# A change to a kernel

A Trainium2 kernel in Tile for eight cores. Each change is traced through the code before it is run; then its result is given, and at the end why.

## The inputs

From the reference program:

~~~python
kernel_name = 'mk_seq_postln_d2_jaxref_r8_9a316b'
~~~

The reference program's inputs, by name, type and shape, before any split over the cores:

~~~text
L0_attn_x: bfloat16 [16, 256, 128]
L0_attn_q_w: bfloat16 [16, 64, 128]
L0_attn_q_b: bfloat16 [16, 1, 64]
L0_attn_k_w: bfloat16 [16, 64, 128]
L0_attn_k_b: bfloat16 [16, 1, 64]
L0_attn_v_w: bfloat16 [16, 64, 128]
L0_attn_v_b: bfloat16 [16, 1, 64]
L0_attn_l_w: bfloat16 [128, 1024]
L0_attn_l_b: bfloat16 [1, 128]
L0_ffn_gate_w: bfloat16 [64, 128]
L0_ffn_gate_bias: bfloat16 [64]
L0_ffn_Wg: bfloat16 [64, 88, 128]
L0_ffn_Wu: bfloat16 [64, 88, 128]
L0_ffn_Wd: bfloat16 [64, 128, 88]
L0_ffn_Sg: bfloat16 [176, 128]
L0_ffn_Su: bfloat16 [176, 128]
L0_ffn_Sd: bfloat16 [128, 176]
L1_attn_wq: bfloat16 [128, 128]
L1_attn_bq: bfloat16 [128]
L1_attn_wk: bfloat16 [128, 128]
L1_attn_bk: bfloat16 [128]
L1_attn_wv: bfloat16 [128, 128]
L1_attn_bv: bfloat16 [128]
L1_attn_wo: bfloat16 [128, 128]
L1_attn_bo: bfloat16 [128]
L1_attn_rot_cos: bfloat16 [512, 4]
L1_attn_rot_sin: bfloat16 [512, 4]
L1_ffn_CB: bfloat16 [128, 128]
L1_ffn_SCB: bfloat16 [128]
L1_ffn_bias: bfloat16 [128]
~~~

## The kernel

This version passes the check below.

~~~python
import contextlib
import numpy as np
import ml_dtypes
import concourse.bass as bass
from concourse import mybir
BF = mybir.dt.bfloat16
F32 = mybir.dt.float32
AF = mybir.ActivationFunctionType
OP = mybir.AluOpType
AX = mybir.AxisListType
def input_shard_spec():
    return {"L0_attn_x": (("core_a", "core_b", "hbm"), None, None)}
def _consts():
    ident = np.eye(128, dtype=np.float32)
    sel = np.zeros((128, 4, 128), np.float32)
    for eg in range(4):
        for p in range(128):
            sel[eg * 16 + p // 8, eg, p] = 1.0
    p = np.arange(128)
    kmask = np.zeros((128, 64), np.float32)
    kmask[:] = (((p % 32) // 8)[:, None] == (np.arange(64) // 16)[None, :])
    vmask = np.zeros((128, 32), np.float32)
    vmask[:] = (((p % 64) // 16)[:, None] == (np.arange(32) // 8)[None, :])
    rep8 = (np.arange(128)[None, :] % 8 == p[:, None]).astype(np.float32)
    return np.concatenate([ident, sel.reshape(128, 512), kmask, vmask, rep8], axis=1)
def kernel(tc, ins, outs):
    nc = tc.nc
    out = outs[0]
    PE, DVE, ACT, POOL, SP = nc.tensor, nc.vector, nc.scalar, nc.gpsimd, nc.sync
    cst_d = nc.inline_tensor(_consts().astype(ml_dtypes.bfloat16), name="cst_bf")
    id32_d = nc.inline_tensor(np.eye(128, dtype=np.float32), name="cst_id32")
    with (
        tc.sbuf_pool(name="w", bufs=1) as W,
        tc.sbuf_pool(name="work", bufs=2) as S,
        tc.psum_pool(name="ps", bufs=4) as PS,
        tc.psum_pool(name="pm", bufs=2) as PM,
        tc.psum_pool(name="pacc", bufs=2) as PA,
        contextlib.ExitStack() as stack,
        tc.manual_schedule(),
    ):
        def wt(shape, name, d=BF):
            return W.tile(shape, d, name=name)
        def mm(name="mm", d=F32):
            return PM.tile([128, 2048 // (4 if d == F32 else 2)], d, name=name, tag="mm")
        def sb(name="s"):
            return PS.tile([128, 512], F32, name=name, tag="s")
        l0 = contextlib.ExitStack()
        W0 = l0.enter_context(tc.sbuf_pool(name="l0", bufs=1))
        def w0(shape, name, d=BF):
            return W0.tile(shape, d, name=name)
        x_d = ins["L0_attn_x"]
        xT = w0([128, 512], "xT")
        wkT = w0([128, 1024], "wkT")
        wqT = w0([128, 1024], "wqT")
        wvT = w0([128, 1024], "wvT")
        kb = wt([128, 8], "kb")
        vb = w0([128, 1024], "vb")
        cst = wt([128, 128 + 512 + 64 + 32 + 128], "cst")
        ident = cst[:, 0:128]
        sel = cst[:, 128:640].rearrange("p (g q) -> p g q", g=4)
        kmask = cst[:, 640:704]
        vmask = cst[:, 704:736]
        rep8 = cst[:, 736:864]
        id32 = wt([128, 128], "id32", F32)
        xtok = wt([128, 4, 128], "xtok")
        def hpd(k):
            return ins[k][:, :, :].rearrange("h p d -> (h p) d")
        def bload(eng, key, n, name, pool=None):
            t = (pool or wt)([128, n], name)
            eng.dma_start(out=t[:], in_=ins[key][:, :].flatten().partition_broadcast(128)
                          if len(ins[key].shape) == 2 else ins[key][:].partition_broadcast(128))
            return t
        wdn = [wt([128, 16, 88], f"wdn{g}") for g in range(4)]
        lwT = w0([128, 8, 128], "lwT")
        gwT = wt([128, 64], "gwT")
        sgT = wt([128, 176], "sgT")
        suT = wt([128, 176], "suT")
        wgT = [wt([128, 128, 11], f"wgT{g}") for g in range(4)]
        wuT = [wt([128, 128, 11], f"wuT{g}") for g in range(4)]
        sdn = wt([128, 176], "sdn")
        def load_wdn(g):
            SP.dma_start(out=wdn[g][:], in_=ins["L0_ffn_Wd"][g * 16:(g + 1) * 16].rearrange("e h i -> h e i"))
        POOL.dma_start(out=kb[:], in_=ins["L0_attn_k_b"][:, :, :].flatten().rearrange("(a q) -> q a", q=128))
        mhalf = wt([128, 2], "mhalf", F32)
        POOL.memset(mhalf[:], -0.5)
        SP.dma_start_transpose(xT[:], x_d[:, :, :].rearrange("b s d -> (b s) d"))
        SP.dma_start_transpose(wkT[:], hpd("L0_attn_k_w"))
        SP.dma_start_transpose(wqT[:], hpd("L0_attn_q_w"))
        SP.dma_start_transpose(wvT[:], hpd("L0_attn_v_w"))
        SP.dma_start(out=vb[:], in_=ins["L0_attn_v_b"][:, :, :].flatten().partition_broadcast(128))
        POOL.dma_start(
            out=xtok[:].rearrange("p (b i) d -> p b (i d)", b=2),
            in_=x_d[:, :, :].rearrange("b (p i) d -> p b (i d)", i=2))
        lb = bload(POOL, "L0_attn_l_b", 128, "lb")
        POOL.dma_start(out=id32[:], in_=id32_d[:, :])
        gb = bload(POOL, "L0_ffn_gate_bias", 64, "gb")
        SP.dma_start(out=cst[:], in_=cst_d[:, :])
        load_wdn(0)
        SP.dma_start_transpose(lwT[:], ins["L0_attn_l_w"][:, :])
        SP.dma_start_transpose(gwT[:], ins["L0_ffn_gate_w"][:, :])
        SP.dma_start_transpose(sgT[:], ins["L0_ffn_Sg"][:, :])
        SP.dma_start_transpose(suT[:], ins["L0_ffn_Su"][:, :])
        SP.dma_start(out=sdn[:], in_=ins["L0_ffn_Sd"][:, :])
        for g in range(4):
            SP.dma_start_transpose(wgT[g][:].rearrange("d p a -> d (p a)"),
                                   ins["L0_ffn_Wg"][g * 16:(g + 1) * 16].rearrange("e i d -> (e i) d"))
            SP.dma_start_transpose(wuT[g][:].rearrange("d p a -> d (p a)"),
                                   ins["L0_ffn_Wu"][g * 16:(g + 1) * 16].rearrange("e i d -> (e i) d"))
            if g < 3:
                load_wdn(g + 1)
        sq = {}
        for k in ("wk", "wq", "wv", "wo"):
            sq[k] = wt([128, 128], k + "T1")
            SP.dma_start_transpose(sq[k][:], ins["L1_attn_" + k][:, :])
        cbT0 = wt([128, 128], "cbT0")
        SP.dma_start_transpose(cbT0[:], ins["L1_ffn_CB"][:, :])
        xr = wt([128, 4, 128], "xr", F32)
        POOL.tensor_tensor(xr[:], xtok[:], lb[:].unsqueeze(1).to_broadcast([128, 4, 128]), op=OP.add)
        dmy = wt([128, 1], "dmy", F32)
        wdT = [wt([128, 11, 128], f"wdT{g}") for g in range(4)]
        sdT = wt([128, 2, 128], "sdT")
        def prep_wd(k):
            tp = mm("wdp", BF)
            if k == 6:
                for s in range(2):
                    PE.transpose(tp[:88, s * 128:(s + 1) * 128], sdn[:, s * 88:(s + 1) * 88], ident)
                DVE.tensor_copy(sdT[:88].rearrange("p s h -> p (s h)"), tp[:88, :256])
                return
            idx = list(range(k * 8, min(k * 8 + 8, 44)))
            for n, t in enumerate(idx):
                g, a = divmod(t, 11)
                PE.transpose(tp[:, n * 128:(n + 1) * 128],
                             wdn[g][:].rearrange("h e i -> h (e i)")[:, a:1408:11], ident)
            n0 = 0
            while n0 < len(idx):
                g, a = divmod(idx[n0], 11)
                n1 = n0
                while n1 < len(idx) and idx[n1] // 11 == g:
                    n1 += 1
                DVE.tensor_copy(wdT[g][:, a:a + n1 - n0, :],
                                tp[:, n0 * 128:n1 * 128].rearrange("p (a h) -> p a h", h=128))
                n0 = n1
        P1 = {}
        def load_l1():
            P1["bo"] = bload(SP, "L1_attn_bo", 128, "bo")
            P1["scb"] = bload(SP, "L1_ffn_SCB", 128, "scb")
            P1["fb"] = bload(SP, "L1_ffn_bias", 128, "fb")
            bvr = P1["bvr"] = wt([128, 64], "bvr")
            r8 = P1["r8"] = wt([8, 34], "r8")
            SP.dma_start(out=r8[:, 0:16], in_=ins["L1_attn_bq"][:].rearrange("(c d) -> d c", d=8))
            SP.dma_start(out=r8[:, 16:32], in_=ins["L1_attn_bk"][:].rearrange("(c d) -> d c", d=8))
            for two in range(2):
                SP.dma_start(out=r8[two:8:2, 32:33], in_=ins["L1_attn_rot_cos"][256].unsqueeze(1))
                SP.dma_start(out=r8[two:8:2, 33:34], in_=ins["L1_attn_rot_sin"][256].unsqueeze(1))
            for half in range(2):
                SP.dma_start(
                    out=bvr[half * 64:(half + 1) * 64, :].rearrange("p (j d) -> p j d", d=8),
                    in_=ins["L1_attn_bv"][:].rearrange("(j c d) -> c j d", c=2, d=8)[half].partition_broadcast(64))
            csd = P1["csd"] = wt([128, 8], "csd")
            SP.dma_start(out=csd[:, 0:4], in_=ins["L1_attn_rot_cos"][256].partition_broadcast(128))
            SP.dma_start(out=csd[:, 4:8], in_=ins["L1_attn_rot_sin"][256].partition_broadcast(128))
        load_l1()
        wks = wt([128, 16, 4, 8], "wks")
        wqs = wt([128, 16, 4, 8], "wqs")
        MB = wt([128, 16, 64], "MB")
        cbT = wt([128, 128], "cbT")
        r8s = wt([128, 34], "r8s", F32)
        bqr = r8s[:, 0:16]
        def prep_l1():
            sq2 = wt([128, 8], "sq2", F32)
            csd = P1["csd"]
            POOL.tensor_tensor(sq2[:], csd[:], csd[:], op=OP.mult)
            c2 = wt([128, 4], "c2", F32)
            POOL.tensor_tensor(c2[:], sq2[:, 0:4], sq2[:, 4:8], op=OP.add)
            kscale = wt([128, 4], "kscale", F32)
            POOL.tensor_scalar(kscale[:], c2[:], float(1.0 / np.sqrt(8.0)), None, op0=OP.mult)
            wk_sc = wt([128, 128], "wk_sc")
            POOL.tensor_tensor(
                wk_sc[:].rearrange("m (c k two) -> m c k two", c=16, two=2),
                sq["wk"][:].rearrange("m (c k two) -> m c k two", c=16, two=2),
                kscale[:].unsqueeze(1).unsqueeze(3).to_broadcast([128, 16, 4, 2]), op=OP.mult)
            POOL.tensor_copy(wks[:], wk_sc[:].rearrange("m (c d) -> m c d", d=8).unsqueeze(2).to_broadcast([128, 16, 4, 8]))
            POOL.tensor_copy(wqs[:], sq["wq"][:].rearrange("m (c d) -> m c d", d=8).unsqueeze(2).to_broadcast([128, 16, 4, 8]))
            r8p = mm("r8p")
            PE.matmul(r8p[:, :34], rep8[:8], P1["r8"][:], start=True, stop=True)
            DVE.tensor_copy(r8s[:], r8p[:, :34])
            cq2 = wt([128, 2], "cq2", F32)
            POOL.tensor_tensor(cq2[:], r8s[:, 32:34], r8s[:, 32:34], op=OP.mult)
            krow = wt([128, 1], "krow", F32)
            POOL.tensor_tensor(krow[:], cq2[:, 0:1], cq2[:, 1:2], op=OP.add)
            bks = wt([128, 16], "bks", F32)
            POOL.tensor_scalar(bks[:], r8s[:, 16:32], krow[:], float(1.0 / np.sqrt(8.0)), op0=OP.mult, op1=OP.mult)
            POOL.tensor_tensor(MB[:], kmask.unsqueeze(1).to_broadcast([128, 16, 64]),
                               bks[:].unsqueeze(2).to_broadcast([128, 16, 64]), op=OP.mult)
            sc127 = wt([128, 128], "sc127", F32)
            POOL.tensor_scalar(sc127[:], P1["scb"][:], 1.0 / 127.0, None, op0=OP.mult)
            POOL.tensor_tensor(cbT[:], cbT0[:], sc127[:], op=OP.mult)
        def layernorm(zp, res, y):
            z = S.tile([128, 2, 128], F32, name="z")
            DVE.tensor_tensor(z[:], zp, res, op=OP.add)
            st = S.tile([128, 2, 6], F32, name="st")
            mv = S.tile([128, 2, 2], F32, name="mv")
            for i in range(2):
                DVE.bn_stats(st[:, i, :], z[:, i, :])
            for i in range(2):
                DVE.bn_aggr(mv[:, i, :], st[:, i, :])
            ve = S.tile([128, 2], F32, name="ve")
            POOL.tensor_scalar(ve[:], mv[:, :, 1], 1e-5, None, op0=OP.add)
            rs = S.tile([128, 2], F32, name="rs")
            POOL.tensor_tensor(rs[:], ve[:], mhalf[:], op=OP.pow)
            for i in range(2):
                DVE.tensor_scalar(y[:, i, :], z[:, i, :], mv[:, i, 0:1], rs[:, i:i + 1],
                                  op0=OP.subtract, op1=OP.mult)
        V = w0([128, 4, 1024], "V")
        qT = w0([128, 8, 512], "qT")
        kT = w0([128, 8, 512], "kT")
        den0 = wt([128, 2, 8, 2, 2], "den0", F32)
        rden0 = wt([128, 2, 8, 2, 2], "rden0", F32)
        ctxT = w0([128, 8, 512], "ctxT")
        x1 = wt([128, 4, 128], "x1", F32)
        x1T = wt([128, 512], "x1T")
        x1Tl = wt([128, 512], "x1Tl")
        def proj_qk(hp):
            kp = mm()
            PE.matmul(kp[:], wkT[:, hp * 128:(hp + 1) * 128], xT[:], start=True, stop=True)
            DVE.tensor_scalar(kT[:, hp, :], kp[:], kb[:, hp:hp + 1], None, op0=OP.add)
            qp = mm()
            PE.matmul(qp[:], wqT[:, hp * 128:(hp + 1) * 128], xT[:], start=True, stop=True)
            if hp < 2 or hp % 2:
                ACT.activation(qT[:, hp, :], qp[:], AF.Copy)
            else:
                DVE.tensor_copy(qT[:, hp, :], qp[:])
        def proj_v(tt, half):
            vp = mm()
            PE.matmul(vp[:], xT[:, tt * 128:(tt + 1) * 128], wvT[:, half * 512:(half + 1) * 512], start=True, stop=True)
            DVE.tensor_tensor(V[:, tt, half * 512:(half + 1) * 512], vp[:], vb[:, half * 512:(half + 1) * 512], op=OP.add)
        def scores(b, hp):
            E = W0.tile([128, 2, 2, 256], BF, name="E", bufs=6)
            sps = [sb("s0"), sb("s1")]
            for kt in range(2):
                for hl in range(2):
                    r = slice(hl * 64, hl * 64 + 64)
                    c0 = b * 256 + kt * 128
                    PE.matmul(sps[hl][:, kt * 256:(kt + 1) * 256], kT[r, hp, c0:c0 + 128],
                              qT[r, hp, b * 256:(b + 1) * 256], start=True, stop=True)
            for hl in range(2):
                for kt in range(2):
                    ACT.activation(E[:, hl, kt, :], sps[hl][:, kt * 256:(kt + 1) * 256], AF.Exp,
                                   scale=0.125, accum_out=den0[:, b, hp, kt, hl:hl + 1])
            return E
        cps = {}
        def scale_v(b, hp):
            DVE.reciprocal(rden0[:, b, hp], den0[:, b, hp])
            vs = W0.tile([128, 2, 2, 64], BF, name="vs", bufs=5)
            POOL.tensor_tensor(
                vs[:], V[:, 2 * b:2 * b + 2, hp * 128:(hp + 1) * 128].rearrange("p k (h e) -> p k h e", h=2),
                rden0[:, b, hp].unsqueeze(3).to_broadcast([128, 2, 2, 64]), op=OP.mult)
            return vs
        def ctx(b, hp, E, vs):
            if hp % 2 == 0:
                cps[b] = PA.tile([128, 512], F32, name="cp", tag="acc")
            cp = cps[b]
            for kt in range(2):
                for hl in range(2):
                    PE.matmul(cp[hl * 64:hl * 64 + 64, (hp % 2) * 256:(hp % 2) * 256 + 256], vs[:, kt, hl, :],
                              E[:, hl, kt, :], start=(kt == 0), stop=(kt == 1))
            if hp % 2 == 1:
                DVE.tensor_copy(ctxT[:, hp - 1:hp + 1, b * 256:(b + 1) * 256],
                                cp[:].rearrange("p (h q) -> p h q", h=2))
        def oproj(b):
            yp = mm("yp")
            for i in range(2):
                for hp in range(8):
                    PE.matmul(yp[:, i * 128:(i + 1) * 128], ctxT[:, hp, b * 256 + i:(b + 1) * 256:2], lwT[:, hp, :],
                              start=(hp == 0), stop=(hp == 7))
            layernorm(yp[:, :256].rearrange("p (i d) -> p i d", i=2), xr[:, 2 * b:2 * b + 2, :], x1[:, 2 * b:2 * b + 2, :])
        def x1_t(b):
            tp = mm("tp")
            for i in range(2):
                PE.transpose(tp[:, i * 128:(i + 1) * 128], x1[:, 2 * b + i, :], id32[:])
            cs = slice(b * 256, (b + 1) * 256)
            ACT.activation(x1T[:, cs], tp[:, :256], AF.Copy)
            DVE.tensor_tensor(x1Tl[:, cs], tp[:, :256], x1T[:, cs], op=OP.subtract)
        def half_tile(n, b):
            R, wg, wu, _ = weights(n)
            gu = sb("gu")
            cs = slice(b * 256, (b + 1) * 256)
            PE.matmul(gu[:R, 0:256], wg, x1T[:, cs], start=True, stop=True)
            PE.matmul(gu[:R, 256:512], wu, x1T[:, cs], start=True, stop=True)
            if b == 0:
                live[n] = (S.tile([128, 512], BF, name="A0", bufs=HALF), S.tile([128, 512], BF, name="U0", bufs=HALF))
            A, U = live[n]
            ACT.activation(A[:R, cs], gu[:R, 0:256], AF.Silu)
            ACT.activation(U[:R, cs], gu[:R, 256:512], AF.Copy)
        tiles = [("s", s) for s in range(2)] + [(g, a) for g in range(4) for a in range(11)]
        NT, EARLY, HALF = len(tiles), 14, 8
        live = {}
        def weights(n):
            g, a = tiles[n]
            if g == "s":
                return 88, sgT[:, a * 88:(a + 1) * 88], suT[:, a * 88:(a + 1) * 88], sdT[:88, a, :]
            return 128, wgT[g][:, :, a], wuT[g][:, :, a], wdT[g][:, a, :]
        steps = [(b, hp) for b in range(2) for hp in range(8)]
        extra = {0: [lambda: proj_v(0, 0), lambda: proj_v(1, 0)],
                 2: [lambda: proj_v(0, 1)], 3: [lambda: proj_v(1, 1)],
                 5: [lambda: proj_v(2, 0)], 6: [lambda: proj_v(3, 0)], 7: [lambda: prep_wd(0)],
                 8: [lambda: proj_v(2, 1), lambda: proj_v(3, 1)], 9: [lambda: prep_wd(1)], 10: [lambda: prep_wd(2)],
                 11: [lambda: prep_wd(3), lambda: prep_wd(6)],
                 12: [lambda: oproj(0)], 13: [lambda: prep_wd(4)], 14: [lambda: x1_t(0), lambda: prep_wd(5)]}
        proj_qk(0)
        proj_qk(1)
        pend, pend2 = [], []
        for n, (b, hp) in enumerate(steps):
            pend.append((b, hp, scores(b, hp)))
            if b == 0 and hp + 2 < 8:
                proj_qk(hp + 2)
            if len(pend) > 1:
                pb, ph, E = pend.pop(0)
                pend2.append((pb, ph, E, scale_v(pb, ph)))
            for f in extra.get(n, []):
                f()
            if len(pend2) > 2:
                ctx(*pend2.pop(0))
        pb, ph, E = pend.pop(0)
        pend2.append((pb, ph, E, scale_v(pb, ph)))
        half_tile(0, 0)
        half_tile(1, 0)
        ctx(*pend2.pop(0))
        half_tile(2, 0)
        ctx(*pend2.pop(0))
        half_tile(3, 0)
        ctx(*pend2.pop(0))
        half_tile(4, 0)
        oproj(1)
        for n in range(5, HALF):
            half_tile(n, 0)
        x1_t(1)
        lg = mm("lg")
        for tt in range(4):
            cs = slice(tt * 128, (tt + 1) * 128)
            PE.matmul(lg[:, tt * 64:(tt + 1) * 64], x1T[:, cs], gwT[:], start=True, stop=False)
            PE.matmul(lg[:, tt * 64:(tt + 1) * 64], x1Tl[:, cs], gwT[:], start=False, stop=True)
        th = wt([128, 256], "th", F32)
        ACT.activation(th[:], lg[:, :256], AF.Tanh, scale=0.5)
        sc = wt([128, 4, 64], "sc", F32)
        DVE.tensor_scalar(sc[:].rearrange("p a e -> p (a e)"), th[:], 0.5, 0.5, op0=OP.mult, op1=OP.add)
        scc = wt([128, 4, 64], "scc", F32)
        DVE.tensor_tensor(scc[:], sc[:], gb[:].unsqueeze(1).to_broadcast([128, 4, 64]), op=OP.add)
        g3 = scc[:].rearrange("p a (g e) -> p (a g) e", e=8)
        hi = wt([128, 32, 4], "hi", F32)
        lo = wt([128, 32, 4], "lo", F32)
        DVE.tensor_tensor(hi[:], g3[:, :, 0:4], g3[:, :, 4:8], op=OP.max)
        DVE.tensor_tensor(lo[:], g3[:, :, 0:4], g3[:, :, 4:8], op=OP.min)
        for n in (2, 1):
            nh = wt([128, 32, n], f"hi{n}", F32)
            nl = wt([128, 32, n], f"lo{n}", F32)
            na = wt([128, 32, n], f"la{n}", F32)
            DVE.tensor_tensor(na[:], hi[:, :, 0:n], hi[:, :, n:2 * n], op=OP.min)
            DVE.tensor_tensor(nl[:], lo[:, :, 0:n], lo[:, :, n:2 * n], op=OP.max)
            DVE.tensor_tensor(nl[:], nl[:], na[:], op=OP.max)
            DVE.tensor_tensor(nh[:], hi[:, :, 0:n], hi[:, :, n:2 * n], op=OP.max)
            hi, lo = nh, nl
        NEG, POS = -1.0e30, 1.0e30
        gsx = wt([128, 4, 12], "gsx", F32)
        POOL.memset(gsx[:], NEG)
        DVE.tensor_tensor(gsx[:, :, 0:8], hi[:].rearrange("p (a g) o -> p a (g o)", a=4),
                          lo[:].rearrange("p (a g) o -> p a (g o)", a=4), op=OP.add)
        g8 = wt([128, 4, 8], "g8", F32)
        grep = wt([128, 4, 12], "grep", F32)
        for tt in range(4):
            DVE.max(g8[:, tt, :], gsx[:, tt, 0:8])
        DVE.memset(g8[:, :, 4:8], NEG)
        for tt in range(4):
            DVE.match_replace(grep[:, tt, :], g8[:, tt, :], gsx[:, tt, :], POS)
        gm = wt([128, 4, 8], "gm", F32)
        DVE.tensor_scalar(gm[:], grep[:, :, 0:8], 1.0e29, None, op0=OP.is_ge)
        msk = wt([128, 4, 64], "msk", F32)
        DVE.tensor_tensor(msk[:].rearrange("p a (g e) -> p (a g) e", e=8), g3,
                          gm[:].rearrange("p a g -> p (a g)").unsqueeze(2).to_broadcast([128, 32, 8]), op=OP.mult)
        e8 = wt([128, 4, 8], "e8", F32)
        rep = wt([128, 4, 64], "rep", F32)
        sw = wt([128, 4, 64], "sw", F32)
        swn = wt([128, 4], "swn", F32)
        for tt in range(4):
            DVE.max(e8[:, tt, :], msk[:, tt, :])
        for tt in range(4):
            DVE.match_replace(rep[:, tt, :], e8[:, tt, :], msk[:, tt, :], POS)
        for tt in range(4):
            DVE.scalar_tensor_tensor(sw[:, tt, :], rep[:, tt, :], 1.0e29, sc[:, tt, :], op0=OP.is_ge, op1=OP.mult,
                                     accum_out=swn[:, tt:tt + 1])
        swe = wt([128, 4], "swe", F32)
        DVE.tensor_scalar(swe[:], swn[:], 1e-20, None, op0=OP.add)
        swr = wt([128, 4], "swr", F32)
        DVE.reciprocal(swr[:], swe[:])
        rw = wt([128, 4, 64], "rw")
        for tt in range(4):
            DVE.tensor_scalar(rw[:, tt, :], sw[:, tt, :], swr[:, tt:tt + 1], 2.5, op0=OP.mult, op1=OP.mult)
        def rw_t():
            rwp = mm("rwp", BF)
            for tt in range(4):
                PE.transpose(rwp[:64, tt * 128:(tt + 1) * 128], rw[:, tt, :], ident)
            DVE.tensor_copy(rwT[:], rwp[:64, :512])
        def rw_bcast(g):
            bp = mm("bp")
            PE.matmul(bp[:], sel[:64, g, :], rwT[:], start=True, stop=True)
            if g % 2:
                ACT.activation(rwb[g][:], bp[:], AF.Copy)
            else:
                DVE.tensor_copy(rwb[g][:], bp[:])
        rwT = wt([64, 512], "rwT")
        rwb = [wt([128, 512], f"rwb{g}") for g in range(4)]
        l0.close()
        late = stack.enter_context(contextlib.ExitStack())
        moe = contextlib.ExitStack()
        every = late.enter_context(tc.sbuf_pool(name="late", bufs=1)).tile([128, 2, 8, 256], BF, name="every")
        M = moe.enter_context(tc.sbuf_pool(name="moe", bufs=1))
        acc = PA.tile([128, 512], F32, name="acc", tag="acc")
        def up_gate(n, by_act):
            R, wg, wu, _ = weights(n)
            pool = mm if n % 3 == 2 and n >= EARLY else sb
            gp, up = pool("gp"), pool("up")
            PE.matmul(gp[:R], wg, x1T[:], start=True, stop=True)
            PE.matmul(up[:R], wu, x1T[:], start=True, stop=True)
            A = M.tile([128, 512], BF, name="A", bufs=EARLY - HALF + 7)
            ACT.activation(A[:R], gp[:R], AF.Silu)
            if by_act:
                U = M.tile([128, 512], BF, name="U", bufs=EARLY - HALF + 6)
                ACT.activation(U[:R], up[:R], AF.Copy)
                up = U
            live[n] = (A, up)
        def gate1(n, eng):
            R = weights(n)[0]
            A, U = live[n]
            g = tiles[n][0]
            if g == "s":
                H = M.tile([128, 512], BF, name="H", bufs=10)
                DVE.tensor_tensor(H[:R], U[:R], A[:R], op=OP.mult)
                live[n] = (H, None)
                return
            B = M.tile([128, 512], BF, name="B", bufs=8)
            if eng is POOL:
                POOL.tensor_tensor(B[:], U[:], rwb[g][:], op=OP.mult)
                live[n] = (B, A[:])
            else:
                DVE.tensor_tensor(B[:], U[:], A[:], op=OP.mult)
                live[n] = (B, rwb[g][:])
        def gate2(n):
            B, other = live[n]
            if other is not None:
                H = M.tile([128, 512], BF, name="H", bufs=10)
                DVE.tensor_tensor(H[:], B[:], other, op=OP.mult)
                live[n] = (H, None)
            ready.append(n)
        order, ready = [], []
        def down(n):
            R, _, _, wd = weights(n)
            H, _ = live.pop(n)
            for tt in range(4):
                PE.matmul(acc[:, tt * 128:(tt + 1) * 128], H[:R, tt * 128:(tt + 1) * 128], wd,
                          start=(len(order) == 0 and tt == 0), stop=(len(order) == NT - 1 and tt == 3))
            order.append(n)
        for n in range(HALF):
            half_tile(n, 1)
        for n in range(HALF, EARLY - 1):
            up_gate(n, True)
        rw_t()
        rw_bcast(0)
        up_gate(EARLY - 1, True)
        for g in range(1, 4):
            rw_bcast(g)
        gate1(0, DVE)
        gate1(1, DVE)
        back = list(range(2, EARLY))
        ready += [0, 1]
        fast, slow, prev = [], [], None
        for n in range(EARLY, NT + 1):
            if n < NT:
                up_gate(n, n % 2 == 0)
                if n % 2 == 0:
                    gate1(n, POOL)
            while len(ready) > 2:
                down(ready.pop(0))
            if prev is not None and prev % 2:
                gate1(prev, DVE)
            if back and n % 5 in (0, 2):
                m = back.pop(0)
                gate1(m, DVE)
                fast.append(m)
            if fast:
                gate2(fast.pop(0))
            if prev is not None:
                if prev % 2:
                    fast.append(prev)
                    if slow:
                        gate2(slow.pop(0))
                else:
                    slow.append(prev)
            prev = n
            if n == EARLY + 8:
                prep_l1()
        rest = fast + slow
        for m in back:
            gate1(m, DVE)
            if rest:
                gate2(rest.pop(0))
            rest.append(m)
            while len(ready) > 2:
                down(ready.pop(0))
        for m in rest:
            gate2(m)
        for m in ready:
            down(m)
        ACT.activation(dmy[:], mhalf[:, 0:1], AF.Exp)
        moe.close()
        x2 = wt([128, 4, 128], "x2")
        x2r = wt([128, 4, 128], "x2r", F32)
        x2T = wt([128, 2, 256], "x2T")
        Kb = wt([128, 2, 16, 64], "Kb")
        Qm = wt([128, 2, 16, 4, 16], "Qm")
        Qa = wt([128, 2, 16, 2, 16], "Qa")
        Qs = wt([128, 2, 16, 16], "Qs")
        Qf = wt([128, 2, 2, 16, 8], "Qf")
        Vn = wt([128, 8, 64], "Vn")
        Vb = wt([128, 8, 8, 32], "Vb")
        mine = wt([128, 2, 256], "mine")
        wv_e = sq["wv"][:].rearrange("m (j c d) -> m c j d", c=2, d=8)
        kmb = kmask.unsqueeze(1).to_broadcast([128, 8, 64])
        bo, fb, bvr = P1["bo"], P1["fb"], P1["bvr"]
        def l1_norm(b):
            bs = slice(2 * b, 2 * b + 2)
            layernorm(acc[:, b * 256:(b + 1) * 256].rearrange("p (i d) -> p i d", i=2), x1[:, bs, :], x2[:, bs, :])
            POOL.tensor_tensor(x2r[:, bs, :], x2[:, bs, :], bo[:].unsqueeze(1).to_broadcast([128, 2, 128]), op=OP.add)
            tp = mm("tp2", BF)
            for i in range(2):
                PE.transpose(tp[:, i * 128:(i + 1) * 128], x2[:, 2 * b + i, :], ident)
            DVE.tensor_copy(x2T[:, b, :].rearrange("d (p i) -> d i p", i=2),
                            tp[:, :256].rearrange("d (i p) -> d i p", i=2))
        def l1_proj(b, wsrc, half, dst):
            kp = mm("kp")
            for c8 in range(8):
                c = half * 8 + c8
                for g in range(4):
                    PE.matmul(kp[g * 32:(g + 1) * 32, c8 * 64:(c8 + 1) * 64],
                              wsrc[:, c].rearrange("m h d -> m (h d)"),
                              x2T[:, b, g * 64:(g + 1) * 64], start=True, stop=True)
            DVE.tensor_tensor(dst[:, b, half * 8:half * 8 + 8].rearrange("r c h t -> r c (h t)")
                              if len(dst.shape) == 5 else dst[:, b, half * 8:half * 8 + 8],
                              kp[:].rearrange("r (c t) -> r c t", c=8), kmb, op=OP.mult)
        def l1_k(b, half):
            l1_proj(b, wks, half, Kb)
            cs = slice(half * 8, half * 8 + 8)
            DVE.tensor_tensor(Kb[:, b, cs], Kb[:, b, cs], MB[:, cs], op=OP.add)
        def l1_q(b, half):
            l1_proj(b, wqs, half, Qm)
        def l1_qfin(b):
            DVE.tensor_tensor(Qa[:, b].rearrange("r c h t -> r c (h t)"),
                              Qm[:, b, :, 0:2].rearrange("r c h t -> r c (h t)"),
                              Qm[:, b, :, 2:4].rearrange("r c h t -> r c (h t)"), op=OP.add)
            DVE.tensor_tensor(Qs[:, b], Qa[:, b, :, 0], Qa[:, b, :, 1], op=OP.add)
            DVE.tensor_tensor(Qf[:, b].rearrange("r i t c -> r c i t"),
                              Qs[:, b].rearrange("r (c i) t -> r c i t", i=2),
                              bqr.rearrange("r (c i) -> r c i", i=2).unsqueeze(3).to_broadcast([128, 8, 2, 16]),
                              op=OP.add)
        def l1_v(b):
            vp = mm("vp1")
            for g in range(4):
                for c2i in range(2):
                    PE.matmul(vp[c2i * 64:(c2i + 1) * 64, g * 64:(g + 1) * 64],
                              x2T[:, b, g * 64:(g + 1) * 64], wv_e[:, c2i], start=True, stop=True)
            DVE.tensor_tensor(Vn[:, b * 4:b * 4 + 4], vp[:, :256].rearrange("p (a f) -> p a f", a=4),
                              bvr[:].unsqueeze(1).to_broadcast([128, 4, 64]), op=OP.add)
            for a in range(b * 4, b * 4 + 4):
                POOL.tensor_tensor(Vb[:, a].rearrange("p j (h d) -> p j h d", d=8),
                                  Vn[:, a].rearrange("p (j d) -> p j d", d=8).unsqueeze(2).to_broadcast([128, 8, 4, 8]),
                                  vmask.rearrange("p (h d) -> p h d", d=8).unsqueeze(1).to_broadcast([128, 8, 4, 8]),
                                  op=OP.mult)
        def l1_scores(b, jp):
            E1 = S.tile([128, 4, 512], BF, name="E1", bufs=3)
            sps = [sb(f"l1s{g}") for g in range(4)]
            for j2 in range(2):
                j = jp * 2 + j2
                for g in range(4):
                    r = slice(g * 32, (g + 1) * 32)
                    PE.matmul(sps[g][:, j2 * 256:(j2 + 1) * 256],
                              Kb[r, b, 2 * j:2 * j + 2, :].rearrange("r c t -> r (c t)"),
                              Qf[r, b].rearrange("r i t c -> r (i t c)"), start=True, stop=True,
                              tile_position=(g * 32, 0))
            for g in range(4):
                ACT.activation(E1[:, g, :], sps[g][:], AF.Exp)
            return E1
        nds = {}
        def l1_pv(b, jp, E1):
            if jp == 0:
                nds[b] = PA.tile([128, 512], F32, name="nd", tag="acc")
            nd = nds[b]
            for j2 in range(2):
                j = jp * 2 + j2
                for wi in range(2):
                    for g in range(4):
                        r = slice(g * 32, (g + 1) * 32)
                        PE.matmul(nd[r, wi * 256:(wi + 1) * 256],
                                  Vb[:, b * 4 + g, j, :] if wi == 0 else vmask,
                                  E1[:, g, j2 * 256:(j2 + 1) * 256],
                                  start=(j == 0 and wi == 0), stop=(j == 7 and wi == 1),
                                  tile_position=(0, g * 32))
        def l1_out(b):
            bs = slice(2 * b, 2 * b + 2)
            nd = nds[b]
            rd = S.tile([128, 256], F32, name="rd")
            DVE.reciprocal(rd[:], nd[:, 256:512])
            oT = S.tile([128, 256], BF, name="oT")
            DVE.tensor_tensor(oT[:], nd[:, 0:256], rd[:], op=OP.mult)
            yp = mm("yp1")
            for i in range(2):
                PE.matmul(yp[:, i * 128:(i + 1) * 128], oT[:, i * 128:(i + 1) * 128], sq["wo"][:], start=True, stop=True)
            x3 = S.tile([128, 2, 128], BF, name="x3")
            layernorm(yp[:, :256].rearrange("p (i d) -> p i d", i=2), x2r[:, bs, :], x3)
            x3r = S.tile([128, 2, 128], F32, name="x3r")
            POOL.tensor_tensor(x3r[:], x3[:], fb[:].unsqueeze(1).to_broadcast([128, 2, 128]), op=OP.add)
            tp = mm("tp3", BF)
            for i in range(2):
                PE.transpose(tp[:, i * 128:(i + 1) * 128], x3[:, i, :], ident)
            x3T = S.tile([128, 2, 128], BF, name="x3T")
            DVE.tensor_copy(x3T[:].rearrange("d i p -> d (i p)"), tp[:, :256])
            fp = mm("fp")
            for i in range(2):
                PE.matmul(fp[:, i * 128:(i + 1) * 128], x3T[:, i, :], cbT[:], start=True, stop=True)
            layernorm(fp[:, :256].rearrange("p (i d) -> p i d", i=2), x3r[:], mine[:, b].rearrange("p (i d) -> p i d", i=2))
        def prep(b):
            return [lambda: l1_norm(b), lambda: l1_k(b, 0), lambda: l1_q(b, 0), lambda: l1_q(b, 1),
                    lambda: l1_qfin(b), lambda: l1_k(b, 1), lambda: l1_v(b)]
        with tc.collective(replica_groups=[list(range(8))], shared_outs=[every[:]], sems=2) as cc:
            def send(b):
                cc.remote_dma_broadcast_einops(every[:, b], mine[:, b], remote_sem=cc.sems[b],
                                               repeat="R p f -> S p R f")
            for f in prep(0)[:5]:
                f()
            Es = {(0, 0): l1_scores(0, 0)}
            for f in prep(0)[5:]:
                f()
            p1 = prep(1)
            seq = [(b, jp) for b in range(2) for jp in range(4)]
            for n, (b, jp) in enumerate(seq):
                if n + 1 < 8:
                    Es[seq[n + 1]] = l1_scores(*seq[n + 1])
                l1_pv(b, jp, Es.pop((b, jp)))
                for f in (p1[0:2], p1[2:5], p1[5:7])[n] if n < 3 else []:
                    f()
                if n == 4:
                    l1_out(0)
                    send(0)
            l1_out(1)
            send(1)
            for b in range(2):
                cc.wait_inc(cc.sems[b], 16, acquire=[every[:, b]])
        for b in range(2):
            SP.dma_start(
                out=out[:, :, :].rearrange("(r b) (p i) d -> b p r (i d)", b=2, i=2)[b], in_=every[:, b])
~~~

## The check

Each version is built for the chip and then run in the instruction-level simulator with its race detector on. The run must end, and the outputs must be finite and agree with the reference within bounds. A version can fail by a data race, a semaphore race, a deadlock, NaN or inf, wrong values, a read of memory that it has not written, or a refusal by the build. The simulator fills memory that was never written with NaN and refuses most reads of bytes that still belong to an earlier tile. Tile gives a tile its slot at its first write; tiles of one tag take their slots in the order in which the code first writes them, while other ready work may be reordered; a deadlock over slots is found when the kernel is built.

## Change 1, to the kernel above

~~~diff
--- before.py
+++ after.py
@@ -335,6 +335,7 @@
         for n in range(5, HALF):
             half_tile(n, 0)
         x1_t(1)
+        prep_l1()
         lg = mm("lg")
         for tt in range(4):
             cs = slice(tt * 128, (tt + 1) * 128)
@@ -484,21 +485,23 @@
                 gate1(prev, DVE)
             if back and n % 5 in (0, 2):
                 m = back.pop(0)
-                gate1(m, DVE)
-                fast.append(m)
+                if n % 5:
+                    gate1(m, DVE)
+                    fast.append(m)
+                else:
+                    gate1(m, POOL)
+                    slow.append((n + 2, m))
             if fast:
                 gate2(fast.pop(0))
             if prev is not None:
                 if prev % 2:
                     fast.append(prev)
-                    if slow:
-                        gate2(slow.pop(0))
                 else:
-                    slow.append(prev)
+                    slow.append((n + 1, prev))
+            while slow and slow[0][0] <= n:
+                gate2(slow.pop(0)[1])
             prev = n
-            if n == EARLY + 8:
-                prep_l1()
-        rest = fast + slow
+        rest = fast + [m for _, m in slow]
         for m in back:
             gate1(m, DVE)
             if rest:
~~~

### Trace

1. The hunks, in order.
 - Hunk 1: `prep_l1()` is called right after `x1_t(1)` and before `lg = mm("lg")`. It touches one PM tile of tag `mm` (`r8p`), the W tiles `sq2`, `c2`, `kscale`, `wk_sc`, `wks`, `wqs`, `r8s`, `cq2`, `krow`, `bks`, `MB`, `sc127`, `cbT`, and the POOL, PE and DVE queues.
 - Hunk 2a: back tiles popped at n%5 == 0 go through `gate1(m, POOL)` and enter `slow` as `(n + 2, m)`; those at n%5 == 2 stay on DVE. Tags B, H and A are touched.
 - Hunk 2b: main even tiles enter `slow` as `(n + 1, prev)`, and a `while slow and slow[0][0] <= n` drain replaces the single pop.
 - Hunk 2c: the old `prep_l1()` call at `n == EARLY + 8` goes, and `rest` strips the pair.

2. Hunk 1: is everything `prep_l1` reads written by then? `csd`, `r8`, `scb` come from `load_l1()`, called before the attention steps. `sq["wk"]`, `sq["wq"]` and `cbT0` are loaded by SP before that, and `kmask`, `rep8` lie in `cst`, also loaded by SP. `r8` is filled over all 34 columns: 0:16, 16:32, then columns 32 and 33 through `two:8:2` for both values of `two`, which covers 8 partitions. These are ordinary tile writes, so Tile generates the waits. The function is defined above its new call site, and it is still called once.

3. Does the earlier place form a cycle between queues? PE issues the `r8p` matmul and then the `lg` matmuls. DVE issues `tensor_copy(r8s[:], r8p[:, :34])` after the `x1Tl` subtraction. POOL first does `sq2`, `c2`, `kscale`, `wk_sc`, `wks`, `wqs`, then `cq2`, which waits for that DVE copy, then the rest, then `POOL.memset(gsx[:], NEG)`. DVE needs `gsx` only later. The DVE copy waits for PE, PE waits for the DMA of `r8`, and SP's loads were queued earlier without reading any compute result. Every edge points backward in program order, so no cycle forms.

4. Tag `mm` has 2 slots. The first writes run `tp` (of `x1_t(1)`), `r8p`, `lg`. `lg` needs one of the two earlier tiles free: `tp` is read by ACT and DVE instructions issued before the `r8s` copy, and `r8p` only by that copy. Both releases precede the demand. Removing `r8p` from the loop leaves one fewer `mm` demand there, where `up_gate` takes two at n%3 == 2.

5. Is SBUF space tighter, since the prep tiles are now written while `l0` is open? Their sum is about 5.3 KiB. Rough per-partition sizes: `l0` about 57.5 KiB (V, qT, kT, ctxT 8 KiB each, E 12 KiB, the rest smaller); W with every tile ever made about 100 KiB; S about 36 KiB. Even with all of W counted at once, this comes to roughly 194 KiB, and the Trainium skill's SBUF page gives about 208 KiB usable. The margin exceeds 5 KiB, so the exact bytes are not needed.

6. Hunk 2a: is the POOL operand legal? The skill's PSUM page says GpSimd cannot touch PSUM, so `U` must be in SBUF. The pops occur at n = 15, 17, 20, 22, 25, 27, 30, 32, 35, 37, 40, 42 for m = 2..13. POOL gets m = 2, 4, 6, 8, 10, 12. For m < 8, `live[m]` holds `A0`, `U0` from S. For m = 8, 10, 12 it comes from `up_gate(n, True)`, whose `U` is an M tile filled by ACT. All six are SBUF. None is an "s" tile, since those are 0 and 1. Each is tile (0, a), so `rwb[0]` is read, written by DVE in `rw_bcast(0)` before the loop. Both column halves of `U0` were written by `half_tile(n, 0)` and `half_tile(n, 1)`.

7. Does `gate2` finish such a tile properly? `gate1` on POOL sets `live[n] = (B, A[:])`, and `gate2` multiplies B by A into H. The product U·rwb·A is the same, with one bf16 rounding in another place; even main tiles already use that form. Values stay close.

8. Hunk 2b by hand: does the FIFO hold something back too long?
 - n=14: B14 on POOL.
 - n=15: B2 on POOL; slow = (17,2), (16,14). The head 17 > 15, so nothing drains.
 - n=16: B16, B15; the head still 17, so tile 14, due at 16, waits behind it; fast = [15].
 - n=17: B3; `gate2(15)`; slow gains (18,16); 2 and 14 drain.
 - n=18: B18, B17; `gate2(3)`; 16 drains.
 - n=20: slow = (20,18), (22,4); 18 drains.
 - n=21: (22,20) is appended.
 - n=22: B22, B21, B5; `gate2(5)`; 4 and 20 drain.
 
 The blocking delays tile 14 by one trip only. Pops at n = 25, 35 repeat the odd-n shape of 15, and 30, 40 the shape of 20.

9. Does tag B (8 slots) overflow before its releasing `gate2` is issued? At n=17, when B3 is first written, 14, 2, 16, 15 and 3 are live: 5. At n=22, 4, 20, 22, 21 and 5: 5. `fast` receives fewer entries than before, and it is popped once a trip. The count stays below 8, so no write waits on a later instruction.

10. Tags A (13), U (12) and H (10). A of a POOL tile now lives until `gate2`, two trips longer. At n=17 the A tiles are 8..13 (six) plus 14, 16 and 17: nine. At n=32, A8 still lives while it waits for its drain, but no new back tile enters the tag, so the count does not rise past that level. U is released at `gate1` as before. H: `down` trims `ready` to 2 before the gates, then at most three `gate2` calls follow (n=17: 15, 2, 14), so 5 live. `ready` entries go down in the next trip's PE order, ahead of later H writes.

11. Does the tail lose a tile? Back is empty after n=42; n=45 finds it false. At n=45 (46,44) is appended, and at n=46 it drains; `gate1(45, DVE)` runs and 45 enters `fast`. `rest = fast + [m for _, m in slow]` yields plain indices, so `gate2(m)` gets an integer. All 46 tiles reach `down` once, so `len(order) == NT - 1` still gives the stop, and the first `down` is tile 0 with `start` at tt == 0.

12. Are reads ordered against reuse of `wks`, `MB`, `cbT`? Those W tiles are written once and read only in layer 1, much later.

13. Weighing: no fault was found. The riskiest new access is POOL reading `U` of a back tile; it closes on `U = M.tile([128, 512], BF, name="U", ...)` and on the `U0` tile, both SBUF. Slot counts on B and H stay well under their limits, and the moved block has all inputs already queued. The forecast is a pass, with residual doubt on allocator behaviour at the new early writes.

Verdict before the run: it passes the check (chance of passing: 90 in 100).

### Result

The version passed the check.

## Why change 1 passed

A near version deadlocked:

~~~text
concourse.bass_interp.DeadlockException: Deadlock detected!
Tile B_1413 (needed by I-1414, InstTensorTensor from kernel.py::446) is waiting for a slot of tag 'B' (without tag= or offset=, a tile's tag is its name) of pool 'moe' (bufs=8); all of that tag's slots are held by B_1273, B_1281, B_1305, B_1343, B_1363, B_1375, B_1395, B_1407.
If the tiles on a line above must be live at the same time, raise bufs= for their tag or give some of them another tag.
Core 0, ins I-1416, InstTensorTensor from kernel.py::452 deadlocked waiting for instruction I-1414, InstTensorTensor from kernel.py::446 to start in instruction I-1416
[cut]
~~~

From that version to this one:

~~~diff
--- before.py
+++ after.py
@@ -491,5 +491,5 @@
                 else:
                     gate1(m, POOL)
-                    slow.append(m)
+                    slow.append((n + 2, m))
             if fast:
                 gate2(fast.pop(0))
@@ -497,10 +497,10 @@
                 if prev % 2:
                     fast.append(prev)
-                    if slow:
-                        gate2(slow.pop(0))
                 else:
-                    slow.append(prev)
+                    slow.append((n + 1, prev))
+            while slow and slow[0][0] <= n:
+                gate2(slow.pop(0)[1])
             prev = n
-        rest = fast + slow
+        rest = fast + [m for _, m in slow]
         for m in back:
             gate1(m, DVE)
~~~

Tag `B` has `bufs=8`, and its slots come back only through the `gate2` calls on DVE. The change sends six back tiles (2, 4, 6, 8, 10, 12) through `gate1(m, POOL)` into `slow`, beside every even main tile.

The near version popped one `slow` entry only on trips with odd `prev`, which just matches the even main tiles. Each POOL back tile therefore lengthened the backlog by one entry. After n=37 `slow` holds six entries (8, 30, 32, 10, 34, 36) and `fast` still holds tile 11, which makes seven; at n=38 B38 fills the eighth slot. The `gate1` of 37 on DVE then finds nothing free.

The message lists eight holders and a waiting `InstTensorTensor` at line 446. A second one, I-1416 at line 452, is stuck behind it. The six-line gap fits the DVE multiply in `gate1` and the one in `gate2`. The releasing `gate2` calls sit later in the same DVE queue. The message names no tile index, but it fits trip n=38: there `gate2(11)` is the next DVE multiply after `gate1(37, DVE)`, while at n=42 `gate1(13, DVE)`, again line 446, would come between the two.

Here `while slow and slow[0][0] <= n` drains every due entry at the head, so `slow` does not accumulate, and the traced peak of live B tiles is five. The rule is slot supply against in-order issue, shown by the code and the message. The deadlock was found while building, so nothing of the near version reaches a chip.

The trace in hindsight. Steps 8 and 9 decided it: run by hand, the due-time drain leaves five B tiles live at n=17 (14, 2, 16, 15, 3) and five at n=22 (4, 20, 22, 21, 5), against eight slots. Recounted, both hold. Step 10 holds too: nine A tiles of 13 at n=17, and five H tiles of 10. The pops in step 6 number twelve, matching `range(2, EARLY)`. The trace did not set the new drain against the old single pop, which is where the near version broke. The result settles step 13's doubt about allocation of the early `prep_l1()` tiles, and step 5's rough space total, for the build and simulator only.

To carry over. When a change adds entries to a deferred list whose pops release tile slots, compare entries added and popped per trip, and count live tiles of the tag at the last trips as well as the first.
